# A change to a kernel

A Trainium2 kernel in raw Bass. Each change is traced through the code before it is run; then its result is given, and at the end why.

## The inputs

The reference program's inputs, by name, type and shape:

~~~text
L0_attn_x: float32 [8, 512, 128]
L0_attn_W_in: float32 [128, 1056]
L0_attn_A_log: float32 [32]
L0_attn_dt_bias: float32 [32]
L0_attn_B_norm_bias: float32 [1, 64]
L0_attn_C_norm_bias: float32 [1, 64]
L0_attn_W_out: float32 [256, 128]
L0_ffn_W_r: float32 [128, 128]
L0_ffn_W_k: float32 [128, 128]
L0_ffn_W_v: float32 [128, 128]
L0_ffn_mu_r: float32 [128]
L0_ffn_mu_k: float32 [128]
~~~

## The kernel

This version passes the check below. Parts that the changes do not touch are left out, as marked.

~~~python
from contextlib import ExitStack
import numpy as np
import concourse.bass as bass
from concourse import mybir
F32 = mybir.dt.float32
F32R = mybir.dt.float32r
I32 = mybir.dt.int32
ALU = mybir.AluOpType
ACT = mybir.ActivationFunctionType
AX_X = mybir.AxisListType.X
B, T, D = 8, 512, 128
L = 64
NC_ = T // L
NQ = B // 2
NT = NC_ * NQ
H, P, R, N = 32, 8, 2, 64
DI = H * P
G3 = R + 1
O_BC, O_Z, O_X, O_S = 0, G3 * N, G3 * N + DI, G3 * N + DI + DI * R
NS = 3 * H
WCOLS = O_S + NS
AK = 8
MAX_A = 68.0 / (0.5 * L / 2)
EPS_LN, EPS_RMS = 1e-5, 1e-6
SCALE2_INV = float(N * R)
MAGIC = 1.5 * 2.0 ** 23
TWO_PI_HI = 6.28125
TWO_PI_LO = float(2 * np.pi - 6.28125)
# ... lines 29 to 34 stand in the diff
CS_FIRST, CS_HALF, TABLES_AT = 15, 19, 23
TURN_STEPS = 6
SPLIT_AT = 20
FIRST_MOM = 5
CONSTS = ["ident", "centring", "shift", "edge", "masks", "tri", "ones", "centre", "other", "late", "early", "hot"]
def constants():
    k, m = np.arange(128)[:, None], np.arange(128)[None, :]
    same, kl, ml = k // L == m // L, k % L, m % L
    mid = L // 2 - 1
    mats = {
        "ident": k == m,
        "centring": (k == m) - 1.0 / D,
        "shift": same & (kl == ml + 1),
        "edge": same & (kl == 0) & (ml == L - 1),
        "masks": np.where(m < L, kl < ml, kl == ml),
        "tri": same & (kl <= ml),
        "ones": same,
        "other": ~same,
        "late": ~same & (kl > mid),
        "early": ~same & (kl <= mid),
        "hot": (kl == m) & (m < L),
    }
    mats = {n: v.astype(np.float32) for n, v in mats.items()}
    mats["centre"] = mats["tri"] - (same & (kl <= mid)).astype(np.float32)
    return np.concatenate([mats[n] for n in CONSTS], axis=1).astype(np.float32)
def build(nc, x, w_in, a_log, dt_bias, bc_bias, w_out, w_r, w_k, w_v, mu, consts, out, force_general=False):
    ctx = ExitStack()
    with ctx:
        def sb(name, *shape, dt=F32):
            return ctx.enter_context(nc.sbuf_tensor(name, list(shape), dt))
        def sem(name):
            return ctx.enter_context(nc.semaphore(name))
        def at(buf, i):
            if isinstance(i, int):
                return buf[:, i, :]
            return buf[:, bass.ds(i, 1), :].rearrange("p a n -> p (a n)")
        def wait_past(eng, semaphore, value):
            if not isinstance(value, int) or value > 0:
                eng.wait_ge(semaphore, value)
        def steps(eng, n, body, first=1):
            for k in range(first):
                body(k)
            with eng.Fori(first, n) as k:
                body(k)
        x_all = sb("x_all", 128, NT, D)
        xnT_all = sb("xnT_all", 128, NT, 128)
        o_all = sb("o_all", 128, NT, D)
# ... lines 82 to 155 left out
        def scratch(n):
            return o_all[:].rearrange("p t d -> p (t d)")[:, n * NT * H:(n + 1) * NT * H]\
# ... lines 158 to 170 left out
        def half(h):
            return slice(64 * h, 64 * h + 64)
# ... lines 173 to 177 left out
        x_lo = sb("x_lo", 128, 2, 128, dt=F32R)
        w_hi = sb("w_hi", 128, O_S, dt=F32R)
        w_lo = sb("w_lo", 128, O_S, dt=F32R)
        s_split = sem("w_split")
        bc = sb("bc", 128, G3 * N)
        rot = sb("rot", 128, G3, 2, 2, H)
        turned_bc = sb("turned_bc", 128, NQ, G3, N)
        zs = sb("zs", 128, NQ, DI)
        junk = sb("junk", 128, G3 * N)
        junk_y = sb("junk_y", 128, DI)
        junk_o = sb("junk_o", 128, D)
        msb = sb("msb", 128, 2, R)
        mse = sb("mse", 128, R)
        rb = sb("rb", 128, 2, R)
        wx = sb("wx", 128, 2, 2, H * R)
        x1 = sb("x1", 128, 2, DI * R)
        xg = sb("xg", 128, 2, DI * R)
        bt = sb("bt", 128, 2, 2, 128)
        sg = sb("sg", 128, 2, R, L)
        st = sb("st", 128, NQ, DI)
        sp = sb("sp", 128, DI)
        y = sb("y", 128, 2, DI)
        yt = sb("yt", 128, 2, 128)
        oh = sb("oh", 128, 128)
        xk = sb("xk", 128, DI * R)
        fk = sb("fk", 128, H)
        sk = sb("sk", 128, DI)
        yk = sb("yk", 128, DI)
        names = ("x_hi x_lo zbc_ps x_ps bc_ready rotated bc_turned rs_now x_silu z_silu sq_done mse_ready rb_ready w_ready "
                 "zec_ready x1_ready xg_ready t_ps t_sb sg_ps sg_ready p_ps p_added st_ready inter_ps y_ps y_ready ysq_done "
                 "yt_ps yt_sb o_ps o_sb st_zero weights").split()
        S = {n: sem(n) for n in names}
        G = {n: sem("g_" + n) for n in ("oh x1k fk_ps fk_sb s1 y_ps yk p_ps st zero own".split())}
        fst = sb("fst", 128, 4 * NQ, 6)
        fag = sb("fag", 128, 4 * NQ, 2)
        fmo = sb("fmo", 128, 4 * NQ)
        frs = sb("frs", 128, 4 * NQ)
        fnb = sb("fnb", 128, 4 * NQ)
        wo_mean = sb("wo_mean", 128, 2)
        xn2 = flat(dt_all).rearrange("p (q d) -> p q d", d=D)
        curT = sb("curT", 128, 2 * B, L)
        prevT = sb("prevT", 128, 2 * B, L)
        w_cur = sb("w_cur", 128, 2, D)
        w_prev = sb("w_prev", 128, 2, D)
        ka = sb("ka", 128, 2 * B * L)
        th = sb("th", 128, 2 * NQ, D)
# ... lines 224 to 230 stand in the diff
        stored = sem("stored")
        fac_v, fac_p = sem("factors_vector"), sem("factors_pool")
        def valid(c):
            return 0 <= c < NC_
        def tiles_in(c):
            return slice(c * NQ, c * NQ + NQ)
        def lo(u):
            return UNITS[u][0]
        def hi(u):
            return UNITS[u][1] if u >= 0 else 0
        def tiles_in(u):
            return slice(lo(u), hi(u))
        def slot(i):
            return i // NQ % 2 * NQ + i % NQ
        def slots(u):
            return slice(slot(lo(u)), slot(hi(u) - 1) + 1)
        def columns(u):
            return slice(slots(u).start * 128, slots(u).stop * 128)
        def sequences(u):
            return slice(2 * slots(u).start, 2 * slots(u).stop)
        def n_of(u):
            return hi(u) - lo(u)
        def ahead(u):
            return u - 2 if u < NC_ - 1 else NC_ - 3
        def chunk_of(u):
            return lo(u) // NQ
        def column2(i):
            return i // NQ % 2 * 2 * NQ + i % NQ
        def column3(i):
            return column2(i) + NQ
        rounds = []
        for c in range(2, NC_ + 1):
            rounds.append((column2(lo(c - 2)), column2(lo(c - 2)) + (2 * NQ if c >= 4 else NQ), c - 2, c - 4))
        for u2, u3 in ((7, -1), (8, -1), (-1, 5), (-1, 6), (-1, 7), (-1, 8)):
            first, n = (column2(lo(u2)), n_of(u2)) if u2 >= 0 else (column3(lo(u3)), n_of(u3))
            rounds.append((first, first + n, u2, u3))
        def round2(u):
            return [r[2] for r in rounds].index(u)
        def round3(u):
            return [r[3] for r in rounds].index(u)
# ... lines 271 to 278 stand in the diff
        @block.sync
        def _(sp_):
            for c in range(NC_):
                for h in range(2):
                    sp_.dma_start(x_all[64 * h:64 * h + 64, NQ * c:NQ * c + NQ, :],
                                  x.rearrange("(q h) (c l) d -> h c l q d", h=2, l=L)[h, c]).then_inc(s_x[c], 16)
            sp_.dma_start(w_sb[:, 0:O_S], w_in[:, 0:O_S]).then_inc(s_wp, 16)
            sp_.dma_start(cm[:, 2:], consts[:, 256:].rearrange("p (n m) -> p n m", m=128)).then_inc(s_c2, 16)
            for dst, src in ((wo_sb[:], w_out.rearrange("(k p) n -> p k n", p=128)), (wr_sb[:], w_r), (wk_sb[:], w_k),
                             (wv_sb[:], w_v), (mu_sb[:], mu), (bcb_sb[:], bc_bias.partition_broadcast(128))):
                sp_.dma_start(dst, src).then_inc(s_w2, 16)
            def rows(h):
                return out.rearrange("(q h) (c l) d -> h c l q d", h=2, l=L)[h]
            with sp_.Fori(0, NC_ - 1) as c:
                sp_.wait_ge(C["outv"], (c + 1) * NQ)
                for h in range(2):
                    sp_.dma_start(rows(h)[bass.ds(c, 1)].rearrange("a l q d -> (a l) q d"),
                                  o_all[64 * h:64 * h + 64, bass.ds(c * NQ, NQ)]).then_inc(stored, 16)
            for u in range(NC_ - 1, len(UNITS)):
                sp_.wait_ge(C["outv"], hi(u))
                for h in range(2):
                    sp_.dma_start(rows(h)[NC_ - 1][:, lo(u) % NQ:lo(u) % NQ + n_of(u)],
                                  o_all[64 * h:64 * h + 64, tiles_in(u)]).then_inc(stored, 16)
            sp_.wait_ge(stored, 2 * 16 * len(UNITS))
        @block.gpsimd
        def _(pool):
            pool.dma_start(negA[:], a_log.partition_broadcast(128)).then_inc(s_a, 16)
            pool.dma_start(cm[:, 0:2], consts[:, 0:256].rearrange("p (n m) -> p n m", m=128)).then_inc(s_c, 16)
            pool.dma_start(w_sb[:, O_S:], w_in[:, O_S:]).then_inc(s_w, 16)
            pool.dma_start(dtb_sb[:], dt_bias.partition_broadcast(128)).then_inc(s_dtb, 16)
            nc.gpsimd.memset(halfn[:], -0.5).then_inc(s_ones, 1)
            nc.gpsimd.memset(one[:], 1.0).then_inc(s_ones, 1)
            nc.gpsimd.memset(st[:], 0.0).then_inc(S["st_zero"], 1)
            nc.gpsimd.memset(curT[:], 0.0).then_inc(S["st_zero"], 1)
            pool.wait_ge(s_ones, 2)
            for k in range(NT // AK):
                pool.wait_ge(a_mo, (k + 1) * FIRST_MOM)
                nc.gpsimd.tensor_tensor(rs_all[:, k * AK:k * AK + AK], eps_all[:, k * AK:k * AK + AK], halfn[:, 0:AK],
                                        ALU.pow).then_inc(a_rs, 1)
            def lower_part(n, par):
                pool.wait_ge(S["x_hi"], n + 1)
                if not isinstance(n, int) or n >= 2:
                    pool.wait_ge(S["x_ps"], n - 1)
                    pool.wait_ge(S["zbc_ps"], n - 1)
                nc.gpsimd.tensor_tensor(x_lo[:, par], at(xnT_all, n), x_hi[:, par].bitcast(F32),
                                        ALU.subtract).then_inc(S["x_lo"], 1)
            lower_part(0, 0)
            lower_part(1, 1)
            late_t = slice(SPLIT_AT, NT)
            pool.wait_ge(t_sig, 1)
            pool.wait_ge(t_clip, 2)
            nc.gpsimd.tensor_tensor(g_all[:, late_t], b_all[:, late_t], dt_all[:, late_t], ALU.mult).then_inc(t_g[1], 1)
            pool.wait_ge(t_g[1], 1)
            nc.gpsimd.tensor_tensor(b_all[:, late_t], dt_all[:, late_t], g_all[:, late_t], ALU.subtract)\
                .then_inc(t_b[1], 1)
            pool.wait_ge(s_wo, 1)
            nc.gpsimd.tensor_scalar(wo_mean[:], wo_mean[:], 1.0 / D, None, ALU.mult).then_inc(s_wo, 1)
            pool.wait_ge(s_wo, 2)
            for k in range(2):
                nc.gpsimd.tensor_scalar(wo_sb[:, k], wo_sb[:, k], wo_mean[:, k:k + 1], None,
                                        ALU.subtract).then_inc(s_wo, 1)
            def early(n, par):
                pool.wait_ge(S["sq_done"], n + 1)
                if isinstance(n, int) and n == 0:
                    pool.wait_ge(s_eps, 1)
                nc.gpsimd.tensor_tensor(mse[:], msb[:, par], of_tile(eps_all, n).broadcast_to([128, R]), ALU.add)\
                    .then_inc(S["mse_ready"], 1)
                pool.wait_ge(S["mse_ready"], n + 1)
                nc.gpsimd.tensor_tensor(rb[:, par], mse[:], halfn[:, 0:R], ALU.pow).then_inc(S["rb_ready"], 1)
            def token_factors(n, par):
                pool.wait_ge(S["rb_ready"], n + 1)
                if not isinstance(n, int) or n >= 2:
                    pool.wait_ge(S["xg_ready"], n - 1)
                if isinstance(n, int) and n == 0:
                    pool.wait_ge(S["weights"], 2)
                nc.gpsimd.tensor_tensor(wx[:, par].rearrange("p a (h r) -> p (a h) r", r=R),
                                        w2_of(n).unsqueeze(2).broadcast_to([128, 2 * H, R]),
                                        rb[:, par].unsqueeze(1).broadcast_to([128, 2 * H, R]),
                                        ALU.mult).then_inc(S["w_ready"], 1)
            def decayed_z(n, q):
                pool.wait_ge(S["z_silu"], n + 1)
                nc.gpsimd.tensor_tensor(zs[:, q].rearrange("p (h e) -> p h e", e=P),
                                        zs[:, q].rearrange("p (h e) -> p h e", e=P),
                                        at(ec_all, n).unsqueeze(2).broadcast_to([128, H, P]),
                                        ALU.mult).then_inc(S["zec_ready"], 1)
            def state(i, q):
                pool.wait_ge(S["p_added"], i + 1)
                pool.wait_ge(S["inter_ps"], i + 1)
                nc.gpsimd.tensor_tensor(st[:, q].rearrange("p (h e) -> p h e", e=P),
                                        sp[:].rearrange("p (h e) -> p h e", e=P),
                                        at(f_all, i).unsqueeze(2).broadcast_to([128, H, P]),
                                        ALU.mult).then_inc(S["st_ready"], 1)
            def factors(u):
                pool.wait_ge(fac_v, FAC_STEPS * (u + 1))
                nc.gpsimd.tensor_tensor(tokc[:, 7, tiles_in(u)], tokc[:, 6, tiles_in(u)], halfn[:, 0:n_of(u)],
                                        ALU.pow).then_inc(fac_p, 1)
            def rstd(k):
                used, n2, n3 = last_use(k)
# ... lines 377 to 383 stand in the diff
                if c == 0:
                    pool.wait_ge(S["st_zero"], 2)
                pool.wait_ge(C["tr_sb"], c)
                wait_past(pool, C["r_ps"], c - 1)
# ... lines 388 to 398 stand in the diff
                c, q = divmod(n, NQ)
                if q == 0 and valid(c - 2):
                    rstd(c - 2)
                if q == 1 and valid(c - 2):
# ... lines 403 to 408 stand in the diff
                factors(7)
                rstd(7)
                factors(8)
                carry(7)
                rstd(8)
                pool_outputs(4, slice(0, 4))
                for k in range(9, len(rounds)):
                    rstd(k)
            def step(n, q, general):
                if within(n + 3) and not (isinstance(n, int) and n + 3 < 2):
                    lower_part(n + 3, (q + 3) % 2)
                ffn(n)
                if within(n + 2):
                    early(n + 2, q % 2)
                if within(n + 2):
                    token_factors(n + 2, q % 2)
                    decayed_z(n + 2, (q + 2) % NQ)
                if within(n) and not general and carries(n):
                    state(n, q)
            def tiles(general):
                for n in range(-2, NT - 1):
                    if n == NQ:
                        pool.wait_ge(S["weights"], 4)
                    step(n, n % NQ, general)
                last_ffn()
            pool.wait_ge(prep, FLAG_AT)
            pool.wait_ge(s2, F_AT)
            fl = pool.value_load(flag_i[0:1, 0:1], min_val=0, max_val=1)
            with pool.If(fl > 0):
                tiles(False)
            with pool.Else():
                tiles(True)
        @block.scalar
        def _(act):
            act.wait_ge(s_a, 16)
            nc.scalar.activation(negA[:], negA[:], ACT.Exp).then_inc(s2, 1)
            def copy_in(n, par):
                if not isinstance(n, int) or n >= 2:
                    act.wait_ge(S["x_ps"], n - 1)
                    act.wait_ge(S["zbc_ps"], n - 1)
                    act.wait_ge(S["x_lo"], n - 1)
                if isinstance(n, int) and n < 2:
                    act.wait_ge(a_ev, 1)
                nc.scalar.activation(x_hi[:, par], at(xnT_all, n), ACT.Copy).then_inc(S["x_hi"], 1)
            def evacuate(n):
                act.wait_ge(a_tr, n + 1)
                nc.scalar.activation(xnT_all[:, 4 * n:4 * n + 4], bank[TURN_BANKS[n % 4]][:], ACT.Copy).then_inc(a_ev, 1)
            def tanh_lam(k):
                act.wait_ge(a_scaled, 2 * (k + 1))
                t = slice(k * AK, k * AK + AK)
                nc.scalar.activation(b_all[:, t], s_all[:, t, H:2 * H], ACT.Tanh, scale=0.5).then_inc(a_tanh, 1)
# ... lines 460 to 484 left out
            for j in range(2):
                act.wait_ge(p_cum, 1 + j)
                nc.scalar.activation(ec_all[:, 16 * j:16 * j + 16].rearrange("p t h -> p (t h)"), bank[CUM_BANKS[j]][:],
                                     ACT.Exp, scale=flag[:, 0:1]).then_inc(s2, 1)
                nc.scalar.activation(eg_all[:, 16 * j:16 * j + 16].rearrange("p t h -> p (t h)"), bank[CUM_BANKS[j]][:],
                                     ACT.Exp, scale=flag[:, 1:2]).then_inc(s2, 1)
# ... lines 491 to 497 left out
            def cos_sin(j, t, slots=range(4)):
                act.wait_ge(t_turn[j], TURN_STEPS)
                for slot in slots:
                    src, scale, bias = ((turns, -1.0, halfpi[:, 0:1]), (ang_in, -1.0, 0.0), (ang_in, 1.0, 0.0),
                                        (turns, -1.0, halfpi[:, 0:1]))[slot]
                    nc.scalar.activation(cs_all[:, t, slot * H:slot * H + H], src[:, t], ACT.Sin, scale=scale,
                                         bias=bias).then_inc(s2, 1)
            cos_sin(0, slice(0, NQ))
            def squares(n, par):
# ... lines 507 to 511 left out
                for r in range(R):
                    cols = slice(2 * r * N, (2 * r + 1) * N)
                    nc.scalar.activation(junk[:, cols], bank[0][:, cols], ACT.Square,
                                         scale=float(N) ** -0.5, accum_out=msb[:, par, r:r + 1])
                nc.scalar.activation(junk[:, N:2 * N], bank[0][:, N:2 * N], ACT.Square, scale=float(N) ** -0.5,
# ... lines 517 to 519 left out
            def x_gate(n, par):
                act.wait_ge(S["rs_now"], n + 1)
                act.wait_ge(S["x_ps"], n + 1)
                nc.scalar.activation(x_ps[:], x_ps[:], ACT.Silu, scale=rsn[:, par:par + 1]).then_inc(S["x_silu"], 1)
            def z_gate(n, q):
# ... lines 525 to 527 left out
                nc.scalar.activation(zs[:, q], bank[0][:, O_Z:O_Z + DI], ACT.Silu, scale=rsn[:, q % 2:q % 2 + 1])\
# ... lines 529 to 536 left out
            def late_ysq(i, par):
                act.wait_ge(S["ysq_done"], i)
                act.wait_ge(S["y_ready"], i + 1)
                nc.scalar.activation(junk_y[:], y[:, par], ACT.Square, scale=float(DI) ** -0.5,
                                     accum_out=at(ysq_all, i)).then_inc(S["ysq_done"], 1)
            def late_o(i):
                act.wait_ge(S["o_ps"], i + 1)
                nc.scalar.activation(at(o_all, i), o_ps, ACT.Copy)
                act.wait_ge(S["o_sb"], i)
                nc.scalar.activation(junk_o[:], o_ps, ACT.Square, scale=float(D) ** -0.5,
                                     accum_out=at(osq_all, i)).then_inc(S["o_sb"], 1)
            def empty_ffn_bank(n):
                c, q = divmod(n, NQ)
                if q == 0 and valid(c - 3):
                    k_relu(c - 3)
                if q == 1 and valid(c - 3):
                    gate_r(c - 3)
                if q == 3 and valid(c - 2):
                    turned_x(c - 2)
            def step(n, q):
                if within(n - 2):
                    late_o(n - 2)
                if within(n + 1):
                    x_gate(n + 1, (q + 1) % 2)
                    turned(n + 1, (q + 1) % 2)
                if within(n + 3) and not (isinstance(n, int) and n + 3 < 2):
                    copy_in(n + 3, (q + 3) % 2)
                empty_ffn_bank(n)
                if within(n - 1):
                    late_yt(n - 1)
                if within(n + 2):
                    squares(n + 2, q % 2)
                    rstd_of(n + 2, q % 2)
                    z_gate(n + 2, (q + 2) % NQ)
                if within(n - 1):
                    late_ysq(n - 1, (q + 1) % 2)
            def normed(u, part=slice(0, NQ)):
                act.wait_ge(C["norm_bias"], round2(u) + 1)
                wait_past(act, C["tr_ps"], ahead(u) + 1)
                for i in range(lo(u), hi(u))[part]:
                    k = column2(i)
                    nc.scalar.activation(xn2[:, slot(i)], x_all[:, i], ACT.Identity, scale=frs[:, k:k + 1],
                                         bias=fnb[:, k:k + 1]).then_inc(C["normed"], 1)
            def gate_r(u):
                act.wait_ge(C["r_ps"], u + 1)
                wait_past(act, C["f"], hi(ahead(u)))
                nc.scalar.activation(th[:, slots(u)].rearrange("p q d -> p (q d)"), ffn_bank("r", u)[:, 0:n_of(u) * D],
                                     ACT.Tanh, scale=0.5).then_inc(C["th"], 1)
            def turned_x(u):
                act.wait_ge(C["tr_ps"], u + 1)
                wait_past(act, C["carried"], chunk_of(u))
                wait_past(act, C["r_ps"], ahead(u) + 1)
                b = sequences(u)
                x_t = ffn_bank("t", u)[:, 0:n_of(u) * 128].rearrange("p (b l) -> p b l", l=L)
                nc.scalar.activation(curT[:, b], x_t, ACT.Copy).then_inc(C["tr_sb"], 1)
                nc.scalar.activation(prevT[:, b, 1:], x_t[:, :, 0:L - 1], ACT.Copy).then_inc(C["shifted"], 1)
            def k_relu(u):
                act.wait_ge(C["k_ps"], u + 1)
                wait_past(act, C["v_ps"], ahead(u) + 1)
                nc.scalar.activation(ka[:, columns(u)], ffn_bank("k", u)[:, 0:n_of(u) * 128], ACT.Relu)\
                    .then_inc(C["k_relu"], 1)
# ... lines 598 to 608 stand in the diff
                late_o(NT - 2)
                normed(6, slice(0, 2))
                late_yt(NT - 1)
                late_ysq(NT - 1, 1)
                normed(6, slice(2, 4))
                late_o(NT - 1)
                k_relu(5)
                turned_x(6)
                k_square(5)
                gate_r(5)
                normed(7)
                k_relu(6)
                k_square(6)
                turned_x(7)
                normed(8)
                gate_r(6)
                k_relu(7)
                k_square(7)
                turned_x(8)
                gate_r(7)
                k_relu(8)
                k_square(8)
                gate_r(8)
                outputs(5)
                outputs(6)
                outputs(7)
                outputs(8)
            def ffn(n):
                c, q = divmod(n, NQ)
                if q == 0 and valid(c - 3):
                    k_square(c - 3)
# ... lines 640 to 646 stand in the diff
                ffn(n)
                if n < 0:
                    cos_sin(0, slice(NQ, NT // 2), range(2 * n + 4, 2 * n + 6))
                elif 0 < n < NQ:
                    cos_sin(1, slice(NT // 2, NT), ((0, 1), (2,), (3,))[n - 1])
            last_ffn()
        @block.tensor
        def _(pe):
            pe.wait_ge(s_c, 16)
            pe.wait_ge(s_w, 16)
            nc.tensor.matmul(bank[6][:, 0:NS], c_("centring"), w_sb[:, O_S:], start=True, stop=True).then_inc(s_ws, 1)
            def turn_x(n):
                pe.wait_ge(s_x[n], 32)
                wait_past(pe, a_ev, n - 3)
                for t in range(4 * n, 4 * n + 4):
                    mm = nc.tensor.transpose(bank[TURN_BANKS[n % 4]][:, (t % 4) * 128:(t % 4) * 128 + 128], x_all[:, t],
                                             c_("ident"))
                mm.then_inc(a_tr, 1)
            def project_scalars(n):
                pe.wait_ge(a_ev, n + 1)
                wait_past(pe, a_scaled, n - 2)
                for t in range(4 * n, 4 * n + 4):
                    mm = nc.tensor.matmul(bank[SCALAR_BANKS[n % 3]][:, (t % 4) * NS:(t % 4) * NS + NS], xnT_all[:, t], w_s[:],
                                          start=True, stop=True)
                mm.then_inc(a_mm, 1)
            def centre_w(j):
                pe.wait_ge(s_wp, 16)
                nc.tensor.matmul(bank[W_BANKS[j]][:, 0:480], c_("centring"), w_sb[:, 480 * j:480 * j + 480], start=True,
                                 stop=True).then_inc(s_wc, 1)
            turn_x(0)
            turn_x(1)
            pe.wait_ge(s_ws, 2)
            for n in range(2 * NT // AK):
                if n + 2 < 2 * NT // AK:
                    turn_x(n + 2)
                project_scalars(n)
                if n >= 5 and n < 7:
                    centre_w(n - 5)
            parts = ((x_hi, w_hi), (x_hi, w_lo), (x_lo, w_hi))
            def project_bc(n, par):
                pe.wait_ge(S["x_hi"], n + 1)
                pe.wait_ge(S["x_lo"], n + 1)
                pe.wait_ge(S["z_silu"], n)
                for k, (a, b) in enumerate(parts):
                    mm = nc.tensor.matmul(zbc_ps[:, 0:O_X], a[:, par], b[:, 0:O_X], start=(k == 0), stop=(k == 2))
                mm.then_inc(S["zbc_ps"], 1)
            def project_x(n, par):
# ... lines 694 to 790 left out
            def mix(n, q, par):
                def earlier_tokens(r):
                    within_chunk(par, 0, r, x1[:, par], start=False, stop=False)
                def own_token(r):
                    return within_chunk(par, 1, r, xg[:, par], start=False, stop=(r == R - 1))
                def next_state(r):
                    if carries(n):
                        mm = new_state(r, q, x1[:, par])
# ... lines 799 to 864 left out
            def turn_normed(u):
                pe.wait_ge(C["normed"], hi(u))
                if u == 0:
                    pe.wait_ge(S["weights"], 4)
                elif u < 6:
                    pe.wait_ge(C["f"], hi(u - 1))
# ... lines 871 to 874 left out
                for k, i in enumerate(range(lo(u), hi(u))):
                    mm = nc.tensor.transpose(ffn_bank("t", u)[:, k * 128:k * 128 + 128], xn2[:, slot(i)], c_("ident"))
                mm.then_inc(C["tr_ps"], 1)
            def project_k(u, general, part=(0, 1)):
# ... lines 879 to 889 left out
                if 0 in part:
                    pe.wait_ge(C["shifted"], u + 1)
                    nc.tensor.matmul(k_ps, w_cur[:, 0], cur[:, columns(u)], start=True, stop=False)
                if 1 in part:
# ... lines 894 to 896 left out
            def project_r(u):
# ... lines 898 to 911 left out
                for k, i in enumerate(range(lo(u), hi(u))):
                    r_ps, at_i = ffn_bank("r", u)[:, k * D:k * D + D], slice(slot(i) * 128, slot(i) * 128 + 128)
# ... lines 914 to 916 left out
            def project_v(u):
# ... lines 918 to 928 left out
                for k, i in enumerate(range(lo(u), hi(u))):
                    mm = nc.tensor.matmul(ffn_bank("v", u)[:, k * D:k * D + D], ka[:, slot(i) * 128:slot(i) * 128 + 128],
                                          wv_half[:], start=True, stop=True)
                mm.then_inc(C["v_ps"], 1)
# ... lines 933 to 951 left out
            def ffn(n, general):
                c, q = divmod(n, NQ)
                if q == 0 and valid(c - 3):
                    project_r(c - 3)
                if q == 1 and valid(c - 3):
                    project_v(c - 3)
                if q == 2 and valid(c - 2):
                    turn_normed(c - 2)
                if q == 3 and valid(c - 2):
# ... lines 961 to 995 left out
        def _(dve):
            vec = nc.vector
            def first_stats(k):
                for t in range(AK):
                    if t % NQ == 0:
                        dve.wait_ge(s_x[(k * AK + t) // NQ], 32)
                    vec.bn_stats(bn8[:, k % 2, t], x_all[:, k * AK + t]).then_inc(a_st, 1)
# ... lines 1003 to 1005 left out
                vec.tensor_tensor(mo[:, 1], st8[:, :, 2], st8[:, :, 5], ALU.add).then_inc(a_mo, 1)
# ... lines 1007 to 1009 left out
                vec.scalar_tensor_tensor(out=mo[:, 3], in0=mo[:, 2], scalar=float(D // 4), in1=mo[:, 1], op0=ALU.mult,
                                         op1=ALU.add).then_inc(a_mo, 1)
                dve.wait_ge(a_mo, base + 4)
                vec.tensor_scalar(eps_all[:, k * AK:k * AK + AK], mo[:, 3], 1.0 / D, float(EPS_LN), ALU.mult, ALU.add)\
                    .then_inc(a_mo, 1)
            def scaled(k):
                dve.wait_ge(a_rs, k + 1)
                for n in (2 * k, 2 * k + 1):
                    t = slice(4 * n, 4 * n + 4)
# ... lines 1019 to 1021 left out
                t = slice(k * AK, k * AK + AK)
                dve.wait_ge(a_scaled, 2 * k + 2)
                vec.tensor_tensor(dt_all[:, t], s_all[:, t, 0:H], dtb_sb[:].unsqueeze(1).broadcast_to([128, AK, H]),
                                  ALU.add).then_inc(a_dt, 1)
# ... lines 1026 to 1041 left out
            for j in range(2):
                dve.wait_ge(s_whi, j + 1)
                cols = slice(480 * j, 480 * j + 480)
                vec.tensor_tensor(w_lo[:, cols], bank[W_BANKS[j]][:, 0:480], w_hi[:, cols].bitcast(F32), ALU.subtract)\
                    .then_inc(s_split, 1)
            tiles_of = lambda j: slice(16 * j, 16 * j + 16)
            vec.memset(pre3[:, 0:NQ], 0.0).then_inc(t_pre, 1)
            for j in range(2):
                dve.wait_ge(a_exp, 2 * j + 2)
                dt = dt_all[:, tiles_of(j)]
                vec.tensor_scalar(dt, dt, 1e9, 1.0, ALU.min, ALU.add).then_inc(t_min, 1)
            dve.wait_ge(a_tanh, NT // AK)
            vec.tensor_scalar(b_all[:], b_all[:], 0.5, 0.5, ALU.mult, ALU.add).then_inc(t_sig, 1)
# ... lines 1055 to 1063 left out
            def thetas(j):
                t = tiles_of(j)
                vec.tensor_reduce(mdt[:, t], dt_all[:, t], AX_X, ALU.add).then_inc(t_mdt, 1)
# ... lines 1067 to 1071 left out
                for c in range(max(1, NC_ // 2 * j), NC_ // 2 * (1 + j)):
                    dve.wait_ge(t_pre, c)
                    vec.tensor_tensor(pre3[:, NQ * c:NQ * c + NQ], pre3[:, NQ * c - NQ:NQ * c],
                                      th_all[:, NQ * c - NQ:NQ * c], ALU.add).then_inc(t_pre, 1)
            def first_factors():
                t = slice(0, SPLIT_AT)
# ... lines 1078 to 1081 left out
            def whole_turns(j):
# ... lines 1083 to 1085 left out
                vec.tensor_scalar(tf, bank[ANGLE_BANKS[j]][:], float(1 / (2 * np.pi)), MAGIC, ALU.mult, ALU.add).then_inc(t_turn[j], 1)
# ... lines 1087 to 1089 left out
                vec.scalar_tensor_tensor(out=af, in0=tf, scalar=-TWO_PI_HI, in1=bank[ANGLE_BANKS[j]][:], op0=ALU.mult,
                                         op1=ALU.add).then_inc(t_turn[j], 1)
            def sine_cosine_angles(j):
                tf, af = flat(turns)[:, cols_of(j)], flat(ang)[:, cols_of(j)]
                dve.wait_ge(t_turn[j], 3)
                vec.scalar_tensor_tensor(out=af, in0=tf, scalar=-TWO_PI_LO, in1=af, op0=ALU.mult, op1=ALU.add)\
# ... lines 1096 to 1100 left out
            cols_of = lambda j: slice(512 * j, 512 * j + 512)
# ... lines 1102 to 1109 left out
            vec.tensor_reduce(wo_mean[:], wo_sb[:], AX_X, ALU.add).then_inc(s_wo, 1)
# ... lines 1111 to 1119 left out
            def mixing_weights():
                dve.wait_ge(s_w2, 16 * 6)
                vec.tensor_scalar(one_less_mu[:], mu_sb[:], -1.0, 1.0, ALU.mult, ALU.add).then_inc(s_mix, 1)
# ... lines 1123 to 1131 left out
            def rotations(n, q):
# ... lines 1133 to 1138 left out
                vec.tensor_tensor(turned_bc[:, q].rearrange("p g (j n) -> p g j n", j=2), rot[:, :, 0], rot[:, :, 1],
                                  ALU.add).then_inc(S["bc_turned"], 1)
            def weighted_x(n, par, a):
# ... lines 1142 to 1144 left out
                vec.tensor_tensor((x1, xg)[a][:, par].rearrange("p (a e) -> p a e", e=P),
# ... lines 1146 to 1153 left out
            def state(i, q):
# ... lines 1155 to 1157 left out
                vec.tensor_tensor(sp[:], p_ps, st[:, q], ALU.add).then_inc(S["p_added"], 1)
            def gated_y(n, q, par, general):
# ... lines 1160 to 1164 left out
                if general:
                    vec.tensor_tensor(yk[:], y_ps[par], yk[:], ALU.add).then_inc(G["own"], 1)
                    dve.wait_ge(G["own"], n + 1)
                vec.tensor_tensor(y[:, par], yk[:] if general else y_ps[par], zs[:, q], ALU.mult).then_inc(S["y_ready"], 1)
            def tokens_general(i, q, par):
# ... lines 1170 to 1172 left out
                def token(t):
                    n = i * L + t
                    hot = cm[:, CONSTS.index("hot"), bass.ds(t, 1) if not isinstance(t, int) else slice(t, t + 1)]
# ... lines 1176 to 1178 left out
                    vec.tensor_scalar(xk[:], x1[:, par], hot, None, ALU.mult).then_inc(G["x1k"], 1)
                    dve.wait_ge(G["fk_ps"], n + 1)
                    vec.tensor_copy(fk[:], fk_ps).then_inc(G["fk_sb"], 1)
                    dve.wait_ge(G["fk_sb"], n + 1)
                    wait_past(dve, G["st"], n)
                    wait_past(dve, G["y_ps"], n)
                    vec.tensor_tensor(sk[:].rearrange("p (h e) -> p h e", e=P), st[:, q].rearrange("p (h e) -> p h e", e=P),
                                      fk[:].unsqueeze(2).broadcast_to([128, H, P]), ALU.mult).then_inc(G["s1"], 1)
                    dve.wait_ge(G["y_ps"], n + 1)
                    wait_past(dve, G["yk"], n)
                    dve.wait_ge(G["zero"], i + 1)
                    vec.scalar_tensor_tensor(out=yk[:], in0=y_ps[par], scalar=hot, in1=yk[:], op0=ALU.mult,
                                             op1=ALU.add).then_inc(G["yk"], 1)
                    dve.wait_ge(G["p_ps"], n + 1)
                    dve.wait_ge(G["s1"], n + 1)
                    vec.tensor_tensor(st[:, q], p_ps, sk[:], ALU.add).then_inc(G["st"], 1)
                steps(dve, L, token, first=1 if isinstance(i, int) and i == 0 else 0)
                dve.wait_ge(G["yk"], (i + 1) * L)
            def factor_terms(u):
                t = tiles_in(u)
                dve.wait_ge(S["o_sb"], hi(u))
                dve.wait_ge(S["ysq_done"], hi(u))
                vec.scalar_tensor_tensor(out=tokc[:, 1, t], in0=ysq_all[:, t, 0], scalar=EPS_LN, in1=osq_all[:, t, 0],
                                         op0=ALU.mult, op1=ALU.add).then_inc(fac_v, 1)
                vec.tensor_tensor(tokc[:, 2, t], csq_all[:, t, 0], eps_all[:, t], ALU.add).then_inc(fac_v, 1)
                dve.wait_ge(fac_v, FAC_STEPS * u + 2)
                vec.scalar_tensor_tensor(out=tokc[:, 6, t], in0=tokc[:, 2, t], scalar=EPS_LN * EPS_RMS * SCALE2_INV,
                                         in1=tokc[:, 1, t], op0=ALU.mult, op1=ALU.add).then_inc(fac_v, 1)
            def residual(u):
                dve.wait_ge(fac_p, u + 1)
                for i in range(lo(u), hi(u)):
                    vec.scalar_tensor_tensor(out=x_all[:, i], in0=o_all[:, i], scalar=tokc[:, 7, i:i + 1],
                                             in1=x_all[:, i], op0=ALU.mult, op1=ALU.add).then_inc(C["x1"], 1)
            def stats2(u):
                for i in range(lo(u), hi(u)):
                    dve.wait_ge(C["x1"], i + 1)
                    vec.bn_stats(fst[:, column2(i)], x_all[:, i]).then_inc(C["stats"], 1)
            def moments(k):
                used, n2, n3 = last_use(k)
                wait_past(dve, C["norm_bias"], used)
                wait_past(dve, C["pow"], used)
                wait_past(dve, C["stats"], hi(rounds[k][2]))
                wait_past(dve, C["stats3"], hi(rounds[k][3]))
                t = slice(rounds[k][0], rounds[k][1])
                for j in range(t.start, t.stop):
                    vec.bn_aggr(fag[:, j], fst[:, j]).then_inc(C["agg"], 1)
                dve.wait_ge(C["agg"], aggregated(k))
                vec.tensor_scalar(fmo[:, t], fag[:, t, 1], EPS_LN, None, ALU.add).then_inc(C["mom"], 1)
            def norm_biases(k):
# ... lines 1228 to 1241 stand in the diff
                                             op0=ALU.add, op1=ALU.mult).then_inc(C["f"], 1)
            def stats3(u):
                for i in range(lo(u), hi(u)):
                    dve.wait_ge(C["f"], i + 1)
                    vec.bn_stats(fst[:, column3(i)], ff[:, slot(i)]).then_inc(C["stats3"], 1)
            def last_residual(u):
                dve.wait_ge(C["pow"], round3(u) + 1)
                dve.wait_ge(C["x1"], hi(u))
                for i in range(lo(u), hi(u)):
                    vec.scalar_tensor_tensor(out=o_all[:, i], in0=ff[:, slot(i)], scalar=frs[:, column3(i):column3(i) + 1],
                                             in1=x_all[:, i], op0=ALU.mult, op1=ALU.add).then_inc(C["res"], 1)
            def ffn(n):
                c, q = divmod(n, NQ)
                if q == 0 and valid(c - 2):
# ... lines 1256 to 1262 stand in the diff
                if q == 2 and valid(c - 3):
                    gated_v(c - 3)
                    stats3(c - 3)
                if q == 3 and 0 <= c - 1 < NC_ - 2:
                    residual(c - 1)
                    stats2(c - 1)
            def last_ffn(general):
                stats2(6)
                moments(6)
                factor_terms(7)
                if general:
                    tokens_general(NT - 1, NQ - 1, 1)
                gated_y(NT - 1, NQ - 1, 1, general)
                norm_biases(6)
                residual(7)
                stats2(7)
                moments(7)
                last_residual(4)
                factor_terms(8)
                norm_biases(7)
                residual(8)
                stats2(8)
                moments(8)
                gated_v(5)
                norm_biases(8)
                stats3(5)
                moments(9)
                gated_v(6)
                norm_biases(9)
                last_residual(5)
                stats3(6)
                moments(10)
                gated_v(7)
                stats3(7)
                moments(11)
                gated_v(8)
                stats3(8)
                moments(12)
                norm_biases(10)
                last_residual(6)
                norm_biases(11)
                last_residual(7)
                norm_biases(12)
                last_residual(8)
            def step(n, q, general):
                if within(n - 1):
                    if general:
# ... lines 1310 to 1378 left out
~~~

## The check

Each version is built for the chip and then run in the instruction-level simulator with its race detector on. The run must end, and the outputs must be finite and agree with the reference within bounds. A version can fail by a data race, a semaphore race, a deadlock, NaN or inf, wrong values, a read of memory that it has not written, or a refusal by the build. The simulator fills memory that was never written with NaN and refuses most reads of bytes that still belong to an earlier tile.

## Change 1, to the kernel above

~~~diff
--- before.py
+++ after.py
@@ -29,6 +29,7 @@
 PI_IN = 3.1415925
 FAC_STEPS = 3
 LAST_SPLIT = 2
+POOL_UNITS = 3
 UNITS = [(c * NQ, c * NQ + NQ) for c in range(NC_ - 1)] + [(NT - NQ, NT - NQ + LAST_SPLIT), (NT - NQ + LAST_SPLIT, NT)]
 FLAG_AT = 6
 S_A, S_LN, S_CUM, F_AT = 1, 3, (5, 7), 10
@@ -224,7 +225,7 @@
         wv_half = sb("wv_half", 128, D)
         ff = sb("ff", 128, 2 * NQ, D)
         cnames = ("x1 stats agg mom pow norm_bias normed tr_ps tr_sb carried shifted k_ps k_relu k_act r_ps th "
-                  "v_ps f stats3 res outv").split()
+                  "v_ps f stats3 scaled_f res outv").split()
         C = {n: sem("c_" + n) for n in cnames}
         s_mix = sem("mixing_weights")
         s_wo = sem("w_out_centred")
@@ -271,8 +272,13 @@
         def last_use(k):
             for j in range(k - 1, -1, -1):
                 if rounds[j][0] < rounds[k][1] and rounds[k][0] < rounds[j][1]:
-                    return j + 1, hi(rounds[j][2]), hi(rounds[j][3])
-            return 0, 0, 0
+                    return j + 1, hi(rounds[j][2]), rounds[j][3]
+            return 0, 0, -1
+        def wait_added(eng, u):
+            if u < POOL_UNITS:
+                wait_past(eng, C["scaled_f"], hi(u))
+            else:
+                eng.wait_ge(C["res"], hi(u) - hi(POOL_UNITS - 1))
         def aggregated(k):
             return sum(r[1] - r[0] for r in rounds[:k + 1])
         block = ctx.enter_context(nc.Block())
@@ -377,7 +383,7 @@
                 pool.wait_ge(C["mom"], k + 1)
                 wait_past(pool, C["norm_bias"], used)
                 wait_past(pool, C["normed"], n2)
-                wait_past(pool, C["res"], n3)
+                wait_added(pool, n3)
                 t = slice(rounds[k][0], rounds[k][1])
                 nc.gpsimd.tensor_tensor(frs[:, t], fmo[:, t], halfn[:, 0:t.stop - t.start], ALU.pow).then_inc(C["pow"], 1)
             def carry(c):
@@ -388,11 +394,16 @@
                 to, of = c % 2 * B, (c + 1) % 2 * B
                 nc.gpsimd.tensor_tensor(prevT[:, to:to + B, 0:1], curT[:, of:of + B, L - 1:L],
                                         one[:].unsqueeze(1).broadcast_to([128, B, 1]), ALU.mult).then_inc(C["carried"], 1)
+            def add_residual(u, part):
+                for i in range(lo(u), hi(u))[part]:
+                    pool.wait_ge(C["scaled_f"], i + 1)
+                    pool.wait_ge(C["x1"], i + 1)
+                    nc.gpsimd.tensor_tensor(o_all[:, i], o_all[:, i], x_all[:, i], ALU.add).then_inc(C["outv"], 1)
             def pool_outputs(u, part):
                 pool.wait_ge(C["norm_bias"], round3(u) + 1)
                 pool.wait_ge(C["outv"], lo(u) + part.start)
                 for i in range(lo(u), hi(u))[part]:
-                    pool.wait_ge(C["res"], i + 1)
+                    pool.wait_ge(C["res"], i + 1 - hi(POOL_UNITS - 1))
                     nc.gpsimd.tensor_scalar(o_all[:, i], o_all[:, i], fnb[:, column3(i):column3(i) + 1], None,
                                             ALU.add).then_inc(C["outv"], 1)
             def ffn(n):
@@ -403,6 +414,10 @@
                     carry(c - 2)
                 if q == 2 and valid(c - 1):
                     factors(c - 1)
+                if q == 3 and 0 <= c - 4 < POOL_UNITS:
+                    add_residual(c - 4, slice(0, 2))
+                if q == 1 and 0 <= c - 5 < POOL_UNITS:
+                    add_residual(c - 5, slice(2, 4))
             def last_ffn():
                 rstd(6)
                 carry(6)
@@ -598,11 +613,18 @@
             def k_square(u):
                 act.wait_ge(C["k_relu"], u + 1)
                 nc.scalar.activation(ka[:, columns(u)], ka[:, columns(u)], ACT.Square).then_inc(C["k_act"], 1)
+            def scaled_f(u):
+                act.wait_ge(C["norm_bias"], round3(u) + 1)
+                act.wait_ge(C["x1"], hi(u))
+                for i in range(lo(u), hi(u)):
+                    k = column3(i)
+                    nc.scalar.activation(o_all[:, i], ff[:, slot(i)], ACT.Identity, scale=frs[:, k:k + 1],
+                                         bias=fnb[:, k:k + 1]).then_inc(C["scaled_f"], 1)
             def outputs(u):
                 act.wait_ge(C["norm_bias"], round3(u) + 1)
                 act.wait_ge(C["outv"], lo(u))
                 for i in range(lo(u), hi(u)):
-                    act.wait_ge(C["res"], i + 1)
+                    act.wait_ge(C["res"], i + 1 - hi(POOL_UNITS - 1))
                     nc.scalar.activation(o_all[:, i], o_all[:, i], ACT.Identity,
                                          bias=fnb[:, column3(i):column3(i) + 1]).then_inc(C["outv"], 1)
             def last_ffn():
@@ -640,7 +662,7 @@
                 if q == 1 and valid(c - 2):
                     normed(c - 2)
                 if q == 2 and valid(c - 4):
-                    outputs(c - 4)
+                    (scaled_f if c - 4 < POOL_UNITS else outputs)(c - 4)
             act.wait_ge(S["st_zero"], 2)
             for n in range(-2, NT):
                 step(n, n % NQ)
@@ -1228,14 +1250,16 @@
                 used, n2, n3 = last_use(k)
                 dve.wait_ge(C["pow"], k + 1)
                 wait_past(dve, C["normed"], n2)
-                wait_past(dve, C["outv"], n3)
+                wait_added(dve, n3)
+                if n3 >= POOL_UNITS:
+                    dve.wait_ge(C["outv"], hi(n3))
                 t = slice(rounds[k][0], rounds[k][1])
                 vec.scalar_tensor_tensor(out=fnb[:, t], in0=fag[:, t, 0], scalar=-1.0, in1=frs[:, t], op0=ALU.mult,
                                          op1=ALU.mult).then_inc(C["norm_bias"], 1)
             def gated_v(u):
                 dve.wait_ge(C["th"], u + 1)
                 dve.wait_ge(C["v_ps"], u + 1)
-                wait_past(dve, C["res"], hi(ahead(u)))
+                wait_added(dve, ahead(u))
                 for k, i in enumerate(range(lo(u), hi(u))):
                     vec.scalar_tensor_tensor(out=ff[:, slot(i)], in0=th[:, slot(i)], scalar=1.0,
                                              in1=ffn_bank("v", u)[:, k * D:k * D + D],
@@ -1256,7 +1280,7 @@
                     moments(c - 2)
                 if q == 1 and valid(c - 2):
                     norm_biases(c - 2)
-                if q == 1 and valid(c - 4):
+                if q == 1 and valid(c - 4) and c - 4 >= POOL_UNITS:
                     last_residual(c - 4)
                 if q == 2 and valid(c - 1):
                     factor_terms(c - 1)
~~~

### Trace

1. Hunks in order.
- Constants: `POOL_UNITS = 3`.
- `cnames`: a semaphore `scaled_f`. No buffer is added.
- `last_use`: its third value becomes a unit index (default -1) instead of a tile count. `wait_added(eng, u)` is new, on `scaled_f` or `res`.
- `rstd`: the `res` wait becomes `wait_added(pool, n3)`.
- Pool: `add_residual` is new (`o_all`, `x_all`, increments `outv`); `pool_outputs` lowers its `res` count by `hi(2)`.
- Pool `ffn`: calls at q == 3 and q == 1.
- Scalar: `scaled_f` is new (`ff`, `frs`, `fnb` to `o_all`); `outputs` lowers its `res` count.
- Scalar `ffn`: units 0 to 2 take `scaled_f` in place of `outputs`.
- Vector: waits in `norm_biases` and `gated_v`; `last_residual` is skipped for units 0 to 2.

2. Numbers. NQ = 4 and NC_ = 8, so units 0 to 6 are tiles 4u..4u+3, unit 7 is 28..29 and unit 8 is 30..31. `hi(POOL_UNITS - 1)` = 12. Rounds 0 to 6 have u2 = k and u3 = k - 2; rounds 7 and 8 have u2 = 7, 8 and u3 = -1; rounds 9 to 12 have u3 = 5 to 8. `round3(0..4)` = 2..6.

3. Does every caller survive the changed return of `last_use`? `moments` unpacks `n3` but does not use it. `rstd` and `norm_biases` pass it to `wait_added`. With -1 or -2, `hi(u)` is 0 and `wait_past` emits nothing. No printed caller still treats it as a count.

4. Does `res` keep matching? `last_residual` now runs for unit 3 (c = 7, q = 1) and then 4 to 8 in `last_ffn`, so after unit u the count is hi(u) - 12. `outputs(3)` waits `i + 1 - 12` = 1..4; `pool_outputs(4)` waits 5..8; `outputs(8)` ends at 20. `wait_added` for u = 3 asks 4, for 4 asks 8, for 5 asks 12. All agree. Whether an unprinted line waits on `res` cannot be seen.

5. Who writes what `scaled_f(0)` reads? It waits `norm_bias >= 3`, which is round 2. `norm_biases(2)` waited `pow >= 3`, so `frs` is ready; `rstd(2)` waited `mom`; `moments(2)` waited `wait_past(dve, C["stats3"], hi(rounds[k][3]))` = 4, and `stats3(0)` waited each `f`. So `ff`, `frs` and `fnb` are all complete through that chain.

6. May `scaled_f` overwrite `o_all` tiles that `residual` still reads? It waits `act.wait_ge(C["x1"], hi(u))`, and `x1` is incremented by the very instruction that reads `o_all[:, i]`. The earlier `late_o` write is ordered too: `factor_terms` waits `o_sb >= hi(u)`. The `late_o` copy itself has no increment, but the following Square on the same strict FIFO queue carries `o_sb`, as in the lines not changed, and `scaled_f` comes many ScalarE instructions later and after `x1`.

7. `add_residual(u, part)`: tile i is read after `scaled_f >= i + 1` and `x1 >= i + 1`. `scaled_f` is raised by one engine in tile order 0..11, so the count names the tile. `x_all[:, i]` has no printed writer after `residual`. Each tile's operation touches only its own tile, so the Trainium skill's GPSIMD page, which says consecutive Pool instructions are no barrier between cores, has no pair here to bite on.

8. Values: before, (ff·frs + x) + fnb; now (ff·frs + fnb) + x. Equal up to rounding. Identity with pointer scale and bias is the form `normed` uses, and the Pool add has only SBUF fp32 operands, which that engine may reach.

9. Is anything overwritten before `scaled_f` reads it? Round k rewrites the columns of round k - 2. `rstd(4)` has `n3` = 0 and waits `scaled_f >= 4`; `rstd(5)` waits 8; `rstd(6)` waits 12. `norm_biases` waits the same before it writes `fnb`. `scaled_f` reads both in one instruction, so one wait covers both buffers.

10. Later rounds: round 7 (columns 8..9) and round 8 (10..11) overlap round 5, `n3` = 3: `res >= 4`, and `fnb` also `outv >= 16`. Round 9 (12..15) likewise. Round 10 (4..7) overlaps round 6, `n3` = 4: `res >= 8`, `outv >= 20`. Rounds 11 and 12 overlap round 9, `n3` = 5: `res >= 12`, `outv >= 24`. These are the old guarantees with shifted counts, since for units 3 and up `fnb` is still read by the final output instruction.

11. `ff` reuse: `gated_v(2)` writes the slots of unit 0 and waits `scaled_f >= 4`; `gated_v(3)` waits 8; `gated_v(4)` waits 12; `gated_v(5)` waits `res >= 4`; `gated_v(6)` 8; `gated_v(7)` and `gated_v(8)` have `ahead` = 5 and wait 12. Each names the last reader of the slot.

12. Can `outv` be met by the wrong increment? Pool raises it 1..12 in order, with units 0, 1, 2 at n = 19/21, 23/25, 27/29. `outputs(3)` on ScalarE waits `outv >= 12` before raising 13..16; `pool_outputs(4)` waits 16; `outputs(5)` waits 20. The raising engines are handed over by waits, so the sync waits of 4, 8, 12 and so on name settled tiles, and the store of chunk c follows the final Pool add.

13. Deadlock at the first trip? Pool at n = 19 waits on ScalarE's `scaled_f(0)`, issued in `ffn(18)` after `step(18)`. That needs `norm_bias` 3 from Vector n = 17, fed by `rstd(2)` at Pool n = 16. The printed waits of ScalarE's `step(18)` reach Pool no further than its step 18: `copy_in(21)` needs `x_lo >= 20`, raised at Pool n = 16; `decayed_z` and `token_factors` for tile 20 come at Pool n = 18. Tile 17's y needs nothing of Pool step 19. Even `lower_part(22)` precedes `ffn(19)`. No cycle appears in the printed lines.

14. Middle and last trips: `gated_v(2)` at Vector n = 22 needs ScalarE n = 18; `gated_v(4)` at n = 30 needs n = 26. `outputs(3)` at ScalarE n = 30 needs Pool n = 29, whose add needs `scaled_f` 12 from ScalarE n = 26. Pool's loop runs to n = NT - 2 = 30, so the n = 29 half is issued, and both If arms call `step`. In `last_ffn`, Pool's `pool_outputs(4)` needs `outv` 16 from ScalarE n = 30 and `res` 8 from `last_residual(4)`, which stands after `moments(7)`; `norm_biases(7)` follows it and needs `pow` 8, raised by `rstd(7)` ahead of `pool_outputs`. Acyclic.

15. Removed waits: `last_residual` gave Vector a `pow` and an `x1` wait for units 0 to 2. `norm_biases` keeps `pow >= k + 1` just before, and `stats2` keeps `x1`. ScalarE loses `res` and `outv` waits for those units; its printed later writers (`gate_r`, `normed`, `turned_x`, `k_relu`) carry their own. Unprinted lines 871 to 928 on TensorE cannot be checked for leaning on the lost order.

16. Weighing: no fault was met. The riskiest new access is ScalarE's read of `frs`/`fnb`/`ff` for units 0 to 2 against their next rewrite, closed by `wait_added(pool, n3)`, `wait_added(dve, n3)` and `wait_added(dve, ahead(u))`. What remains is a hidden wait on old `res` counts or a cycle through unprinted lines. The forecast is that the version passes.

Verdict before the run: it passes the check (chance of passing: 88 in 100).

### Result

The version passed the check. It also gave the right result on a Trainium2 chip.

## Why change 1 passed

A near version deadlocked:

~~~text
DeadlockException: Deadlock detected!
simulate(): machine quiescent with 5 timeline(s) still parked — deadlock:
  Core 0: PL waits for ACT, ACT waits for DVE, DVE waits for PL.
  The program has branches, so an instruction said to be still to come may never run.
  Core 0: PL is stuck at I-774 (EventSemaphore, just before kernel.py:407): c_outv (Sem217) is 12 and must be >= 16. ACT I-2569 (Activation, kernel.py:628) would add 1, but comes 1 instruction after I-2568, where ACT is stuck; 31 more instructions would add to it.
[cut]
~~~

From that version to this one:

~~~diff
--- before.py
+++ after.py
@@ -30,5 +30,5 @@
 FAC_STEPS = 3
 LAST_SPLIT = 2
-POOL_UNITS = 4
+POOL_UNITS = 3
 UNITS = [(c * NQ, c * NQ + NQ) for c in range(NC_ - 1)] + [(NT - NQ, NT - NQ + LAST_SPLIT), (NT - NQ + LAST_SPLIT, NT)]
 FLAG_AT = 6
@@ -663,5 +663,5 @@
                     normed(c - 2)
                 if q == 2 and valid(c - 4):
-                    scaled_f(c - 4)
+                    (scaled_f if c - 4 < POOL_UNITS else outputs)(c - 4)
             act.wait_ge(S["st_zero"], 2)
             for n in range(-2, NT):
@@ -1281,4 +1281,6 @@
                 if q == 1 and valid(c - 2):
                     norm_biases(c - 2)
+                if q == 1 and valid(c - 4) and c - 4 >= POOL_UNITS:
+                    last_residual(c - 4)
                 if q == 2 and valid(c - 1):
                     factor_terms(c - 1)
~~~

The weakest place is the tail of Pool's loop. `add_residual` is called only from Pool's `ffn`, at `0 <= c - 4 < POOL_UNITS` and `0 <= c - 5 < POOL_UNITS`, and `last_ffn` has no call. The loop is `range(-2, NT - 1)`, so its last n is 30. With `POOL_UNITS = 3` the last half, unit 2 at c = 7, q = 1, falls at n = 29 and is issued. Unit 3 is left to `last_residual(3)` and `outputs(3)`; ScalarE issues the latter at n = 30.

The near version had `POOL_UNITS = 4`, and ScalarE's `ffn` called `scaled_f` for every unit that its loop reaches, 0 to 3. Unit 3's two Pool halves then need n = 31 and n = 33, which never come. So `c_outv` stops at 12, while `pool_outputs(4, slice(0, 4))` waits for `lo(4)` = 16: "c_outv (Sem217) is 12 and must be >= 16". Even the "31 more" fits: 11 left in `outputs`, 4 in the stuck `pool_outputs`, and 12 + 4 in the other branch arm. The rounds after 8 wait for `rstd` calls placed behind `pool_outputs`, so likely Vector lacks `pow` and ScalarE lacks `norm_bias`.

The rule comes from the code: every unit needs an issuer of its `outv` increments, either in that engine's loop at an n that the loop reaches or in its `last_ffn`.

The trace in hindsight. The forecast was right. Step 14 decided it: "Pool's loop runs to n = NT - 2 = 30, so the n = 29 half is issued" is the margin that the near version lacked, and step 12 gives the matching `outv` handover. Recounted: `res` 4, 8, 12 and 20, `round3` 2 to 6, the columns of rounds 7 to 12 and the slots all hold. The doubts left by steps 4, 15 and 16, a hidden `res` wait, unprinted TensorE lines and a hidden cycle, are settled for this run by the pass. Step 13's claims on tiles 17 and 20 rested partly on left-out lines. The correct chip result agrees, though one run cannot show that every ordering is safe there.

To carry over. When work on a pipelined unit moves to another engine with a lag, compute the loop index of the last unit's last part and compare it with that engine's loop end and its tail code. Then check that the semaphore count waited for in the tail can still be reached.
